# A change to a kernel

A Trainium2 kernel in raw Bass. Each change is traced through the code before it is run; then its result is given, and at the end why.

## The inputs

The reference program's inputs, by name, type and shape:

~~~text
x: float32 [16, 512, 512]
adj: float32 [16, 512, 512]
L0_gnn_router_w: float32 [512, 4]
L0_gnn_router_b: float32 [4]
L0_gnn_expert_w: float32 [4, 512, 512]
L0_gnn_bn_gamma: float32 [4, 512]
L0_gnn_bn_beta: float32 [4, 512]
L1_gnn_Wq: float32 [512, 512]
L1_gnn_Wk: float32 [512, 512]
L1_gnn_Wv: float32 [512, 512]
L1_gnn_Wo: float32 [512, 512]
~~~

## The kernel

This version passes the check below. Parts that the changes do not touch are left out, as marked.

~~~python
from contextlib import ExitStack
import concourse.bass as bass
from concourse import mybir
P = 128
ALU = mybir.AluOpType
ACT = mybir.ActivationFunctionType
AX = mybir.AxisListType
F32 = mybir.dt.float32
F32R = mybir.dt.float32r
U32 = mybir.dt.uint32
B, N, H = 16, 512, 512
NT = N // P
E = 4
HEADS, HD = 16, 32
G = HEADS // NT
J = 4
STEPS = G * NT
EPS = 1e-5
LOWEST = -3.0e38
QSCALE = float(H) ** -0.5 / 2.0
# ... lines 21 to 24 left out
AHEAD = STEPS // 2
O_STEPS = {s: i for s, (kind, i, _) in enumerate(SLOTS) if kind == "o"}
O_ADDED = {s + 1: i for s, i in O_STEPS.items()}
O_NORMED = {s + 2: i for s, i in O_STEPS.items()}
Y_STEPS = {4: 0, 5: 1, 6: 2, 8: 3}
# ... lines 30 to 35 stand in the diff
def f32(ap):
    return ap.bitcast(F32)
def gnn_program(nc, x, adj, router_w, router_b, expert_w, bn_gamma, bn_beta, Wq, Wk, Wv, Wo, out):
    outT_dram = nc.dram_tensor("outT_spill", [B, H, N], F32).ap()
    x1_dram = nc.dram_tensor("x1_spill", [B, N, H], F32).ap()
# ... lines 41 to 44 left out
    with ExitStack() as ctx:
        sems = {}
        def sem(name):
            sems[name] = ctx.enter_context(nc.semaphore(name))
            return sems[name]
        def sb(stack, name, shape, dt=F32):
            return stack.enter_context(nc.sbuf_tensor(name, shape, dt))
        bank = [ctx.enter_context(nc.psum_tensor(f"bank{i}", [P, 512], F32)) for i in range(8)]
        ident = sb(ctx, "ident", [P, P])
# ... lines 54 to 56 left out
        with ExitStack() as l0:
            w_exp = [sb(l0, f"w_exp{p}", [P, E, NT, H], F32R) for p in range(2)]
            raw = [sb(l0, f"w_raw{i}", [P, NT, H]) for i in range(4)]
            w_sel = [sb(l0, f"w_sel{p}", [P, NT, H], F32R) for p in range(2)]
            x_raw = sb(l0, "x_raw", [P, NT, H])
            adj_raw = sb(l0, "adj_raw", [P, NT, N])
            x_part = [sb(l0, f"x_part{p}", [P, NT, H], F32R) for p in range(2)]
            adjT = [sb(l0, f"adjT{p}", [P, NT, N], F32R) for p in range(2)]
            zT = [sb(l0, f"zT{p}", [P, NT, N], F32R) for p in range(2)]
# ... lines 66 to 73 stand in the diff
            index8 = sb(l0, "index8", [1, 8], U32)
            indexf = sb(l0, "indexf", [1, 8])
            expert_no = sb(l0, "expert_no", [1, E])
            onehot_row = sb(l0, "onehot_row", [1, B, E])
            ones_row = sb(l0, "ones_row", [1, P])
            st_bn = sb(l0, "st_bn", [P, NT, 6])
            mv_now = sb(l0, "mv_now", [P, NT, 2])
            mv = sb(l0, "mv", [P, B, NT * 2])
            gb_rows = sb(l0, "gb_rows", [2 * E * NT, P])
            gam_bet = sb(l0, "gam_bet", [P, 2, E, NT])
            onehot = sb(l0, "onehot", [P, B, E])
            ex2 = sb(l0, "ex2", [P, B, NT])
# ... lines 86 to 91 left out
        with ExitStack() as l1:
            wT = {m: [sb(l1, f"w{m}T{p}", [P, NT, H], F32R) for p in range(2)] for m in "kqvo"}
            kp = sb(l1, "kp", [P, 2, J, N], F32R)
            qp = sb(l1, "qp", [P, 2, J, N], F32R)
            xT = [sb(l1, f"xT{p}", [P, NT, N], F32R) for p in range(2)]
# ... lines 97 to 108 left out
            neg_max = sb(l1, "neg_max", [P, 2, J])
            is_512 = sb(l1, "is_512", [P, NT * J])
            live = sb(l1, "live", [P, NT * J])
            inv_sum = sb(l1, "inv_sum", [P, NT * J])
            st_ln = sb(l1, "st_ln", [P, 2, 2, 6])
            mv_ln = sb(l1, "mv_ln", [P, 2, 2, 2])
            veps = sb(l1, "veps", [P, 2, 2, 1])
            rstd = sb(l1, "rstd", [P, 2, 2, 1])
        consts_made = sem("consts_made")
        ident_zero = sem("ident_zero")
        small_in = sem("small_in")
        experts_in = sem("experts_in")
        experts_hi = sem("experts_hi")
        experts_lo = sem("experts_lo")
        raw_in = [sem(f"raw_in{i}") for i in range(4)]
        adj_in = sem("adj_in")
        x_in = sem("x_in")
        adjT_ps = sem("adjT_ps")
        adjT_hi = sem("adjT_hi")
        adjT_lo = sem("adjT_lo")
# ... lines 129 to 136 stand in the diff
        sel_lo = sem("sel_lo")
        z_ps = sem("z_ps")
        z_hi = sem("z_hi")
        z_lo = sem("z_lo")
        outT_ps = sem("outT_ps")
        outT_sb = sem("outT_sb")
        outT_st = sem("outT_st")
        outT_mv = sem("outT_mv")
        outT_kept = sem("outT_kept")
        outT_spilled = sem("outT_spilled")
        onehot_ps = sem("onehot_ps")
        bn_chain = sem("bn_chain")
        bn_pow = sem("bn_pow")
        bn_ready = sem("bn_ready")
        w_ps = sem("w_ps")
        w_hi = sem("w_hi")
        w_lo = sem("w_lo")
# ... lines 154 to 158 left out
        y_sum = sem("y_sum")
# ... lines 160 to 167 left out
        xT_hi = sem("xT_hi")
        xT_lo = sem("xT_lo")
        dense_ps = {m: sem(f"dense_ps_{m}") for m in "kqvo"}
# ... lines 171 to 194 left out
        f_eps = sem("f_eps")
        f_rstd = sem("f_rstd")
# ... lines 197 to 212 stand in the diff
            else:
                count = eng.to_reg(count)
                eng.wait_ge(ident_zero, 1)
                eng.wait_ge(sem, count)
        def layer0_over(eng):
            eng.wait_ge(outT_ps, NT * B)
            eng.wait_ge(outT_sb, NT * B)
            eng.wait_ge(outT_kept, B)
# ... lines 221 to 232 left out
        def _(sp):
            def load0(b):
                wait_apart(sp, adjT_ps, NT * b)
                sp.dma_start(adj_raw[:, :, :], rows(adj, b)).then_inc(adj_in, 16)
                wait_apart(sp, x_lo, b)
                wait_apart(sp, x_hi, b)
                wait_apart(sp, x_added, 3 * b)
                sp.dma_start(x_raw[:, :, :], rows(x, b)).then_inc(x_in, 16)
            def spill_outT(b):
# ... lines 242 to 255 stand in the diff
                spill_outT(b)
            spill_outT(B - 1)
            def load_adj(b, t, reused):
                if reused:
                    wait_apart(sp, s_max, 64 * (b - 1) + J * (12 + t) + J)
                sp.dma_start(adj_sb[:, t, :], row_tile(adj, b, t)).then_inc(adj1_in[t], 16)
            def load_yT(b):
                wait_apart(sp, y_ps, NT * b)
                sp.dma_start(yT[:, :, :], rows(outT_dram, b)).then_inc(yT_in, 16)
            def pack(m, b, g):
                ring = g % 2
                wait_apart(sp, s_ps, 64 * b + 16 * (g - 1))
                wait_apart(sp, stage_lo[m], NT * b + g + 1)
# ... lines 269 to 273 left out
            def spill_x1(b):
                wait_apart(sp, x1_done, NT * b + NT)
                sp.dma_start(rows(x1_dram, b), z[:, :, :]).then_inc(x1_spilled, 16)
            def store_out(b, t):
                wait_apart(sp, f_done, NT * b + t + 1)
                sp.dma_start(row_tile(out, b, t), z[:, t, :]).then_inc(out_stored[t], 16)
            def load_x(b, t):
                sp.dma_start(z[:, t, :], row_tile(x, b, t)).then_inc(x1_x_in[t], 16)
# ... lines 282 to 292 left out
            def batch(b, par, first, last):
                if not last:
                    load_yT(b + 1)
                for s in range(STEPS):
# ... lines 297 to 315 left out
                    if s == 11:
                        if not last:
                            wait_apart(sp, x1_spilled, 16 * (b + 2))
                            wait_apart(sp, xT_ps, NT * (b + 2))
                        sp.dma_start(z[:, :, :], rows(x1_dram, b)).then_inc(x1_back, 16)
# ... lines 321 to 323 left out
            for t in range(NT):
                wait_apart(sp, out_stored[t], 16 * B)
        @block.gpsimd
        def _(pool):
            nc.gpsimd.memset(ident[:, :], 0.0).then_inc(ident_zero, 1)
# ... lines 329 to 332 left out
            nc.gpsimd.memset(inv_n[:, :], 1.0 / N).then_inc(consts_made, 1)
            nc.gpsimd.memset(ones_row[:, :], 1.0).then_inc(consts_made, 1)
            nc.gpsimd.memset(score8[:, :], LOWEST).then_inc(consts_made, 1)
            for e in range(E):
                nc.gpsimd.memset(expert_no[:, e:e + 1], float(e)).then_inc(consts_made, 1)
            def split_x(b):
                pool.wait_ge(x_hi, b + 1)
                need(pool, z_ps, NT * b)
                for t in range(NT):
# ... lines 342 to 348 stand in the diff
                for j in range(J):
                    pool.dma_start(raw[i][j:P - J + j + 1:J, :, :], by_head[j]).then_inc(raw_in[i], 16)
            for i, w in ((2, Wv), (3, Wo)):
                pool.dma_start(raw[i][:, :, :], w.rearrange("(t p) n -> p t n", p=P)).then_inc(raw_in[i], 16)
            with pool.Fori(0, B - 1) as b:
                split_x(b + 1)
            pool.wait_ge(bn_chain, BN_VAR)
# ... lines 356 to 358 left out
            def layer_norm_rstd(which, b, t, mv_sem, eps_sem, rstd_sem):
                wait_apart(pool, mv_sem, NT * b + t + 1)
                nc.gpsimd.tensor_scalar(veps[:, which, t % 2, :], mv_ln[:, which, t % 2, 1:2], EPS, None,
                                        ALU.add).then_inc(eps_sem, 1)
# ... lines 363 to 365 left out
            def softmax_weights(b, g):
# ... lines 367 to 374 left out
                nc.gpsimd.tensor_tensor(live[:, :], live[:, :], is_512[:, :], ALU.mult).then_inc(live_chain, 1)
# ... lines 376 to 395 left out
        def _(pe):
            mm = nc.tensor.matmul
            def transpose_adj(b):
                pe.wait_ge(adj_in, 16 * b + 16)
                need(pe, adjT_lo, NT * b)
                for mt in range(NT):
                    for nt in range(NT):
                        ins = nc.tensor.transpose(adjT_bank[mt][:, nt * P:(nt + 1) * P],
                                                  adj_raw[:, nt, mt * P:(mt + 1) * P], ident[:, :])
                    ins.then_inc(adjT_ps, 1)
            def z_tiles(b):
                pe.wait_ge(x_lo, b + 1)
                for i in range(NT):
                    if i < 2:
                        need(pe, outT_sb, NT * (b - 1) + 3 + i)
                    else:
                        pe.wait_ge(z_lo, NT * b + i - 1)
                    ps = dense0_bank[i % 2]
                    for mt in range(NT):
                        if i == 0:
                            pe.wait_ge(adjT_lo, NT * b + mt + 1)
                        for n, (a, c) in enumerate(PARTS):
                            ins = mm(ps[:, :], x_part[a][:, mt, i * P:(i + 1) * P], adjT[c][:, mt, :],
                                     start=(mt == 0 and n == 0), stop=(mt == NT - 1 and n == 2))
                    ins.then_inc(z_ps, 1)
            def out_tile(b, i):
                if i == 0:
                    pe.wait_ge(sel_lo, b + 1)
                if i < 2:
                    pe.wait_ge(z_lo, NT * b + 3 + i)
                else:
                    pe.wait_ge(outT_sb, NT * b + i - 1)
                if i == 0:
                    pe.wait_ge(z_lo, NT * b + NT)
                ps = dense0_bank[i % 2]
                for ht in range(NT):
                    for n, (a, c) in enumerate(PARTS):
# ... lines 433 to 461 stand in the diff
                z_tiles(b + 1)
# ... lines 463 to 499 stand in the diff
                if kind == "o" and i == 0 and half == 0:
                    pe.wait_ge(oT_lo, NT * b + NT)
                if kind == "v" and half == 0:
                    pe.wait_ge(xT_lo, NT * b + i + 1)
                if kind == "k" and i == 0 and half == 0:
                    pe.wait_ge(xT_lo, NT * b + NT)
                for t in (2 * half, 2 * half + 1):
                    for n, (a, c) in enumerate(PARTS):
# ... lines 508 to 513 left out
                        ins = mm(ps[:, :], w, m, start=(t == 0 and n == 0), stop=(t == NT - 1 and n == 2))
                if half == 1:
                    ins.then_inc(dense_ps[kind], 1)
            def scores(b, s, heads):
# ... lines 518 to 523 left out
                else:
                    pe.wait_ge(s_max, 64 * b + J * s + 1)
# ... lines 526 to 528 left out
            def weigh_v(b, s, par):
# ... lines 530 to 536 left out
                for mt in range(NT):
                    for j in range(J):
                        c = (g * J + j) * HD
                        ins = mm(pv_bank[j * HD:(j + 1) * HD, t * P:(t + 1) * P], v[:, par, mt, c:c + HD],
                                 probT[:, j, mt, :], start=(mt == 0), stop=(mt == NT - 1), skip_group_check=True)
                ins.then_inc(pv_ps, 1)
            def spread_recip(b, g):
                pe.wait_ge(wide_done, G * b + g + 1)
                for t in range(NT):
                    ins = nc.tensor.transpose(t_bank[0][:, t * P:(t + 1) * P],
                                              recip_wide[:, J * t:J * t + J, :].rearrange("p a d -> p (a d)"),
                                              ident[:, :])
                ins.then_inc(r_ps, 1)
            def prob_transpose(b, s, j):
                pe.wait_ge(exp_done, 64 * b + J * s + j + 1)
                for mt in range(NT):
                    ins = nc.tensor.transpose(t_bank[j % 2][:, mt * P:(mt + 1) * P],
                                              prob[:, s % 2, j, mt * P:(mt + 1) * P], ident[:, :])
                ins.then_inc(p_ps, 1)
            def t_bank_freed(n, b, s):
                if n == 0:
                    need(pe, pT_act, 48 * b + 3 * s)
                else:
# ... lines 560 to 575 stand in the diff
                    dense(kind, 0, i, half, dense_bank[s % 2])
            scores(0, 0, (0, 1, 2))
            scores(0, 0, (3,))
            def batch(b, par, first, last):
                reader = [(freed[SLOTS[s][0]], NT * b + SLOTS[s][1] + 1) for s in (STEPS - 2, STEPS - 1)]
                for s in range(STEPS):
                    kind, i, rel = SLOTS[s]
                    there = is_live(s, first, last)
                    other = (s + 1) % 2
# ... lines 585 to 591 left out
                    def dense_half(half):
                        if there:
                            if half == 0:
                                pe.wait_ge(*reader[s % 2])
                            dense(kind, b + rel, i, half, dense_bank[s % 2])
                    next_scores((0, 1, 2))
                    if group_end:
                        t_bank_freed(0, b, s)
# ... lines 600 to 606 stand in the diff
                    next_scores((3,))
                    if s > 0:
                        weigh_v(b, s - 1, par)
                    elif not first:
# ... lines 611 to 615 left out
                    prob_transpose(b, s, 0)
                    t_bank_freed(1, b, s)
# ... lines 618 to 628 stand in the diff
                    pe.wait_ge(pT_act, 48 * b + 3 * s + 1)
                    prob_transpose(b, s, 2)
# ... lines 631 to 649 left out
        def _(act):
            def copy(dst, src, scale=1.0):
                return nc.scalar.activation(dst, src, ACT.Copy, scale=scale)
            def split_x(b):
                act.wait_ge(x_in, 16 * b + 16)
                need(act, z_ps, NT * b)
                copy(x_part[0][:, :, :], x_raw[:, :, :]).then_inc(x_hi, 1)
            def adjT_high(b):
                need(act, z_ps, NT * b)
                for t in range(NT):
                    act.wait_ge(adjT_ps, NT * b + t + 1)
                    copy(adjT[0][:, t, :], adjT_bank[t][:, :]).then_inc(adjT_hi, 1)
            def pick_expert(b, part):
                if part == 0:
                    wait_apart(act, route, 5 * b + 4)
# ... lines 665 to 667 left out
                copy(w_sel[part][:, :, :], src).then_inc(sel_lo if part else sel_hi, 1)
            def z_high(b, t):
                act.wait_ge(z_ps, NT * b + t + 1)
                need(act, outT_ps, NT * b)
                copy(zT[0][:, t, :], dense0_bank[t % 2][:, :]).then_inc(z_hi, 1)
            def z_and_expert(b):
                z_high(b, 0)
                pick_expert(b, 0)
                z_high(b, 1)
# ... lines 677 to 684 stand in the diff
                        need(act, outT_st, NT * b)
                    copy(outT[:, t, :], dense0_bank[t % 2][:, :]).then_inc(outT_sb, 1)
            split_x(0)
            adjT_high(0)
            for e in range(E):
                act.wait_ge(experts_in, 16 * e + 16)
                copy(w_exp[0][:, e, :, :], raw[e][:, :, :]).then_inc(experts_hi, 1)
            act.wait_ge(experts_lo, E)
            z_and_expert(0)
            def batch0(b):
                adjT_high(b + 1)
                split_x(b + 1)
                copy_outT(b)
                z_and_expert(b + 1)
# ... lines 699 to 720 stand in the diff
                act.wait_ge(dense_ps[kind], NT * b + i + 1)
                if kind == "v":
                    need(act, pv_ps, 16 * (b - 1))
                    copy(v[:, par, i, :], ps[:, :]).then_inc(v_done, 1)
                else:
                    need(act, packed[kind], 64 * (NT * b + i))
                    copy(stage[kind][0][:, :], ps[:, :]).then_inc(stage_hi[kind], 1)
            def exp(b, s, j):
# ... lines 729 to 733 left out
                nc.scalar.activation(prob[:, s % 2, j, :], prob[:, s % 2, j, :], ACT.Exp, scale=2.0,
                                     bias=neg_max[:, s % 2, j:j + 1],
                                     accum_out=row_sum[:, g % 2, J * t + j:J * t + j + 1]).then_inc(exp_done, 1)
            def copy_probT(b, s, j):
                act.wait_ge(p_ps, 64 * b + J * s + j + 1)
                copy(probT[:, j, :, :].rearrange("p a n -> p (a n)"), t_bank[j % 2][:, :]).then_inc(pT_act, 1)
            def copy_recip(b, g):
                act.wait_ge(r_ps, G * b + g + 1)
                need(act, oT_lo, G * b + g)
                copy(recip[:, :], t_bank[0][:, :]).then_inc(r_sb, 1)
            def oT_high(b, g):
                act.wait_ge(o_norm, G * b + g + 1)
                if g == 0:
                    need(act, dense_ps["o"], NT * b)
                copy(oT[0][:, g, :], recip[:, :]).then_inc(oT_hi, 1)
            act.wait_ge(bn_ready, 1)
# ... lines 750 to 756 stand in the diff
                exp(0, 0, j)
            def batch(b, par, first, last):
                for s in range(STEPS):
                    nb, ns = (b, s + 1) if s + 1 < STEPS else (b + 1, 0)
                    ahead = not (last and ns == 0)
                    group_end = s % NT == 0 and not (first and s == 0)
                    gb, gg = (b, s // NT - 1) if s > 0 else (b - 1, G - 1)
# ... lines 764 to 770 stand in the diff
                        oT_high(b if s else b - 1, OT_STEPS[s])
                    if ahead:
# ... lines 773 to 779 stand in the diff
                        dense_out(s, b + rel, 1 - par)
                    if ahead:
# ... lines 782 to 790 left out
        def _(dve):
            tt = nc.vector.tensor_tensor
            def low(dst, ps, hi):
# ... lines 794 to 800 stand in the diff
                    tt(x_sum[:, :], x_sum[:, :], x_raw[:, t, :], ALU.add).then_inc(x_added, 1)
            def adjT_low(b):
                need(dve, z_ps, NT * b)
# ... lines 804 to 813 stand in the diff
                tt(score8[:, 0:E], score_bank[0:1, 0:E], rb[:, :], ALU.add).then_inc(route, 1)
                wait_apart(dve, route, n + 1)
                nc.vector.max(best8[:, :], score8[:, :]).then_inc(route, 1)
                wait_apart(dve, route, n + 2)
                wait_apart(dve, sel_lo, b)
                nc.vector.max_index(index8[:, :], best8[:, :], score8[:, :]).then_inc(route, 1)
                dve.wait_ge(route, n + 3)
                nc.vector.tensor_copy(indexf[:, :], index8[:, :]).then_inc(route, 1)
                dve.wait_ge(route, n + 4)
                nc.vector.tensor_scalar(onehot_row[:, bass.ds(b, 1), :].rearrange("p o e -> p (o e)"),
                                        expert_no[:, :], indexf[:, 0:1], None, ALU.is_equal).then_inc(route, 1)
            def z_low(b):
                need(dve, outT_ps, NT * b)
                for t in range(NT):
                    dve.wait_ge(z_hi, NT * b + t + 1)
                    low(zT[1][:, t, :], dense0_bank[t % 2][:, :], zT[0][:, t, :]).then_inc(z_lo, 1)
            def out_stats(b, t):
                dve.wait_ge(outT_sb, NT * b + t + 1)
                nc.vector.bn_stats(st_bn[:, t, :], outT[:, t, :]).then_inc(outT_st, 1)
                wait_apart(dve, outT_st, NT * b + t + 1)
                if t == 0:
                    wait_apart(dve, outT_kept, b)
                nc.vector.bn_aggr(mv_now[:, t, :], st_bn[:, t, :]).then_inc(outT_mv, 1)
            def keep_stats(b):
                dve.wait_ge(outT_mv, NT * b + NT)
# ... lines 839 to 848 stand in the diff
                tt(w_exp[1][:, e, :, :], raw[e][:, :, :], f32(w_exp[0][:, e, :, :]), ALU.subtract).then_inc(experts_lo, 1)
            z_low(0)
            def batch0(b):
# ... lines 852 to 859 stand in the diff
                keep_stats(b)
                z_low(b + 1)
# ... lines 862 to 887 stand in the diff
            for src, dst in ((mean_b, sum1), (ex2[:, :, :], sum2)):
                link(tt(prod_e, src.rearrange("p b (o t) -> p o t b", o=1).broadcast_to(wide), pick_e, ALU.mult))
                link(nc.vector.tensor_reduce(dst[:, :, :], prod_e, AX.X, ALU.add))
                link(tt(dst[:, :, :], dst[:, :, :],
                        inv_cnt[:, :].rearrange("p (e o) -> p e o", o=1).broadcast_to([P, E, NT]), ALU.mult))
            link(tt(scale_e[:, :, :], sum1[:, :, :], sum1[:, :, :], ALU.mult))
            link(tt(sum2[:, :, :], sum2[:, :, :], scale_e[:, :, :], ALU.subtract))
# ... lines 895 to 897 left out
            link(tt(scale_e[:, :, :], sum2[:, :, :], gam_bet[:, 0, :, :], ALU.mult))
            link(tt(bias_e[:, :, :], sum1[:, :, :], scale_e[:, :, :], ALU.mult))
            link(tt(bias_e[:, :, :], gam_bet[:, 1, :, :], bias_e[:, :, :], ALU.subtract))
            wide = [P, B, NT, E]
            pick_b = onehot[:, :, :].rearrange("p b (o e) -> p b o e", o=1).broadcast_to(wide)
            prod_b = prod[:, :].rearrange("p (b t e) -> p b t e", b=B, t=NT)
# ... lines 904 to 920 stand in the diff
                wait_apart(dve, st_sem, NT * b + t + 1)
                nc.vector.bn_aggr(mv_ln[:, which, t % 2, :], st_ln[:, which, t % 2, :]).then_inc(mv_sem, 1)
            def normalise(which, b, t, rstd_sem, done_sem):
# ... lines 924 to 940 stand in the diff
                dve.wait_ge(stage_hi[kind], NT * b + i + 1)
                low(stage[kind][1][:, :], dense_bank[s % 2][:, :], stage[kind][0][:, :]).then_inc(stage_lo[kind], 1)
            def bias_and_max(b, s, heads):
                g, t = s // NT, s % NT
                if heads[0] == 0:
                    dve.wait_ge(adj1_in[t], 16 * b + 16)
                    need(dve, p_ps, 64 * b + J * (s - 1))
                    if t == 0:
                        need(dve, live_chain, 3 * (G * b + g - 1))
                for j in heads:
                    wait_apart(dve, s_ps, 64 * b + J * s + j + 1)
                    nc.vector.tensor_tensor_reduce(prob[:, s % 2, j, :], s_bank[j][:, :], adj_sb[:, t, :], 1.0, LOWEST,
                                                   ALU.add, ALU.max,
                                                   row_max[:, g % 2, J * t + j:J * t + j + 1]).then_inc(s_max, 1)
            def negate_max(b, s):
                g, t = s // NT, s % NT
                dve.wait_ge(s_max, 64 * b + J * s + J)
                need(dve, exp_done, 64 * b + J * (s - 1))
                nc.vector.tensor_scalar(neg_max[:, s % 2, :], row_max[:, g % 2, J * t:J * t + J], -2.0, None,
                                        ALU.mult).then_inc(neg_done, 1)
            def copy_probT(b, s, j):
                dve.wait_ge(p_ps, 64 * b + J * s + j + 1)
                nc.vector.tensor_copy(probT[:, j, :, :].rearrange("p a n -> p (a n)"),
                                      t_bank[j % 2][:, :]).then_inc(pT_dve, 1)
            def inverse_sum(b, g):
# ... lines 966 to 970 left out
                nc.vector.tensor_tensor(is_512[:, :], live[:, :], inv_sum[:, :], ALU.mult).then_inc(inv_half, 1)
                dve.wait_ge(inv_half, 2 * (G * b + g) + 2)
                nc.vector.tensor_tensor(inv_sum[:, :], inv_sum[:, :], is_512[:, :], ALU.subtract).then_inc(inv_done, 1)
            def weigh(b, g):
                dve.wait_ge(r_sb, G * b + g + 1)
                dve.wait_ge(pv_ps, 16 * b + NT * g + NT)
                tt(recip[:, :], pv_bank[:, :], recip[:, :], ALU.mult).then_inc(o_norm, 1)
            def oT_low(b, g):
                dve.wait_ge(oT_hi, G * b + g + 1)
                low(oT[1][:, g, :], recip[:, :], oT[0][:, g, :]).then_inc(oT_lo, 1)
            def add_residual(b, t, ps):
                dve.wait_ge(x1_back, 16 * b + 16)
                dve.wait_ge(dense_ps["o"], NT * b + t + 1)
                tt(z[:, t, :], ps[:, :], z[:, t, :], ALU.add).then_inc(f_sum, 1)
            def out_stats1(b, t):
                norm_stats(1, b, t, f_sum, f_st, f_mv, f_rstd)
# ... lines 987 to 999 stand in the diff
            bias_and_max(0, 0, (0, 1, 2))
            bias_and_max(0, 0, (3,))
            negate_max(0, 0)
            def batch(b, par, first, last):
                for s in range(STEPS):
# ... lines 1005 to 1025 left out
                    if kind == "o" and there:
                        add_residual(b - 1, i, dense_bank[(s - 1) % 2])
                        out_stats1(b - 1, i)
                    if s in O_NORMED and not first:
                        out_norm(b - 1, O_NORMED[s])
# ... lines 1031 to 1037 stand in the diff
                        weigh(gb, gg)
# ... lines 1039 to 1048 stand in the diff
            oT_low(B - 1, G - 1)
            for t in range(NT):
                add_residual(B - 1, t, dense_bank[t % 2])
# ... lines 1052 to 1057 stand in the diff
    import numpy as _np
    import concourse.bacc as _bacc
# ... lines 1060 to 1072 left out
~~~

## The check

Each version is built for the chip and then run in the instruction-level simulator with its race detector on. The run must end, and the outputs must be finite and agree with the reference within bounds. A version can fail by a data race, a semaphore race, a deadlock, NaN or inf, wrong values, a read of memory that it has not written, or a refusal by the build. The simulator fills memory that was never written with NaN and refuses most reads of bytes that still belong to an earlier tile.

## Change 1, to the kernel above

~~~diff
--- before.py
+++ after.py
@@ -30,6 +30,7 @@
 Y_NORMED = {s + 1: i for s, i in Y_STEPS.items()}
 XT_EARLY, XT_MIDDLE = {8: 0, 9: 1}, {9: 2, 10: 3}
 OT_STEPS = {0: 3, 6: 0, 8: 1, 12: 2}
+W_WITH_OUT = [range(i * NT, (i + 1) * NT) for i in range(NT)]
 def need(eng, sem, count):
     if not isinstance(count, int) or count > 0:
         eng.wait_ge(sem, count)
@@ -66,8 +67,9 @@
             outT = sb(l0, "outT", [P, NT, N])
             x_sum = sb(l0, "x_sum", [P, H])
             inv_n = sb(l0, "inv_n", [P, 1])
-            x_mean = sb(l0, "x_mean", [P, NT])
-            rw = sb(l0, "rw", [P, NT, E])
+            rw = sb(l0, "rw", [P, H, E])
+            x_rw = sb(l0, "x_rw", [P, H])
+            score_part = sb(l0, "score_part", [P, E])
             rb = sb(l0, "rb", [1, E])
             score8 = sb(l0, "score8", [1, 8])
             best8 = sb(l0, "best8", [1, 8])
@@ -129,8 +131,7 @@
         x_hi = sem("x_hi")
         x_lo = sem("x_lo")
         x_added = sem("x_added")
-        mean_ps = sem("mean_ps")
-        mean_sb = sem("mean_sb")
+        scored = sem("scored")
         score_ps = sem("score_ps")
         route = sem("route")
         sel_hi = sem("sel_hi")
@@ -197,16 +198,17 @@
         f_done = sem("f_done")
         out_stored = [sem(f"out_stored{t}") for t in range(NT)]
         freed = {"k": stage_lo["k"], "q": stage_lo["q"], "v": v_done, "o": f_sum}
-        adjT_bank, dense0_bank, mean_bank, score_bank = bank[0:4], bank[4:6], bank[6], bank[7]
+        adjT_bank, dense0_bank, onehot_bank, score_bank = bank[0:4], bank[4:6], bank[6], bank[7]
         s_bank = (bank[0], bank[1], bank[2], bank[0])
         dense_bank = (bank[3], bank[7])
         t_bank, pv_bank = bank[4:6], bank[6]
         def by_feature(ps):
             return ps[:, :].rearrange("p (h n) -> p h n", n=P)
-        def y_bank(t):
-            return dense_bank[(next(s for s, i in Y_STEPS.items() if i == t) + 1) % 2]
-        def xT_bank(t):
-            return dense_bank[t % 2]
+        first_y_bank = (bank[0], bank[1], bank[2], bank[3])
+        first_xT_bank = (bank[4], bank[5], bank[6], bank[7])
+        y_bank = {t: dense_bank[(s + 1) % 2] for s, t in Y_STEPS.items()}
+        xT_bank = {t: dense_bank[s % 2] for s, t in XT_EARLY.items()}
+        xT_bank.update({t: dense_bank[(s + 1) % 2] for s, t in XT_MIDDLE.items()})
         def wait_apart(eng, sem, count):
             if isinstance(count, int):
                 need(eng, sem, count)
@@ -242,14 +244,15 @@
                 wait_apart(sp, outT_sb, NT * b + NT)
                 sp.dma_start(rows(outT_dram, b), outT[:, :, :]).then_inc(outT_spilled, 16)
             load0(0)
+            sp.dma_start(rw[:, :, :].rearrange("p h e -> p (h e)"),
+                         router_w.rearrange("(o h) e -> o (h e)", o=1).broadcast_to([P, H * E])).then_inc(small_in, 16)
+            sp.dma_start(rb[:, :], router_b.rearrange("(o e) -> o e", o=1)).then_inc(small_in, 16)
             for e in range(E):
                 sp.dma_start(raw[e][:, :, :], expert_w[e].rearrange("(t p) n -> p t n", p=P)).then_inc(experts_in, 16)
-            sp.dma_start(rw[:, :, :], router_w.rearrange("(t p) e -> p t e", p=P)).then_inc(small_in, 16)
-            sp.dma_start(rb[:, :], router_b.rearrange("(o e) -> o e", o=1)).then_inc(small_in, 16)
+            load0(1)
             for n, w in enumerate((bn_gamma, bn_beta)):
                 sp.dma_start(gb_rows[n * E * NT:(n + 1) * E * NT, :],
                              w.rearrange("e (t p) -> (e t) p", p=P)).then_inc(small_in, 16)
-            load0(1)
             spill_outT(0)
             with sp.Fori(1, B - 1) as b:
                 load0(b + 1)
@@ -342,7 +345,6 @@
                     ins = nc.gpsimd.tensor_tensor(x_part[1][:, t, :], x_raw[:, t, :], f32(x_part[0][:, t, :]),
                                                   ALU.subtract)
                 ins.then_inc(x_lo, 1)
-            split_x(0)
             pool.wait_ge(experts_lo, E)
             for i, w in enumerate((Wk, Wq)):
                 by_head = w.rearrange("(t j d) n -> j d t n", j=J, d=HD)
@@ -433,29 +435,28 @@
                         ins = mm(ps[:, :], w_sel[a][:, ht, i * P:(i + 1) * P], zT[c][:, ht, :],
                                  start=(ht == 0 and n == 0), stop=(ht == NT - 1 and n == 2))
                 ins.then_inc(outT_ps, 1)
-            def x_mean_product(b):
-                pe.wait_ge(x_added, 3 * b + 3)
-                need(pe, mean_sb, b)
-                for t in range(NT):
-                    ins = mm(mean_bank[:, t:t + 1], x_sum[:, t * P:(t + 1) * P], inv_n[:, :], start=True, stop=True)
-                ins.then_inc(mean_ps, 1)
             def score_product(b):
-                pe.wait_ge(mean_sb, b + 1)
+                pe.wait_ge(scored, E * b + E)
                 need(pe, route, 5 * b)
-                for t in range(NT):
-                    ins = mm(score_bank[0:1, 0:E], x_mean[:, t:t + 1], rw[:, t, :], start=(t == 0), stop=(t == NT - 1))
-                ins.then_inc(score_ps, 1)
+                mm(score_bank[0:1, 0:E], inv_n[:, :], score_part[:, :], start=True, stop=True).then_inc(score_ps, 1)
+            def weight_transpose(n):
+                i, ht = n // NT, n % NT
+                if ht == 0:
+                    pe.wait_ge(raw_in[i], 16 * (J if i < 2 else 1))
+                if n >= NT:
+                    pe.wait_ge(w_lo, n - NT + 1)
+                for dt in range(NT):
+                    ins = nc.tensor.transpose(bank[n % NT][:, dt * P:(dt + 1) * P],
+                                              raw[i][:, dt, ht * P:(ht + 1) * P], ident[:, :])
+                ins.then_inc(w_ps, 1)
             pe.wait_ge(consts_made, 5 + E)
-            pe.wait_ge(small_in, 16 * 4)
             transpose_adj(0)
-            x_mean_product(0)
             score_product(0)
             z_tiles(0)
             def batch0(b):
                 transpose_adj(b + 1)
                 out_tile(b, 0)
                 out_tile(b, 1)
-                x_mean_product(b + 1)
                 out_tile(b, 2)
                 score_product(b + 1)
                 out_tile(b, 3)
@@ -463,37 +464,25 @@
             batch0(0)
             with pe.Fori(1, B - 1) as b:
                 batch0(b)
+            pe.wait_ge(small_in, 16 * 4)
+            pe.wait_ge(route, 5 * B)
+            nc.tensor.transpose(onehot_bank[:, B * E:B * E + 2 * E * NT], gb_rows[:, :], ident[0:2 * E * NT, 0:2 * E * NT])
+            mm(onehot_bank[:, 0:B * E], ones_row[:, :], onehot_row[:, :, :].rearrange("p b e -> p (b e)"),
+               start=True, stop=True).then_inc(onehot_ps, 1)
             for i in range(NT):
+                for n in W_WITH_OUT[i]:
+                    weight_transpose(n)
                 out_tile(B - 1, i)
-            pe.wait_ge(route, 5 * B)
-            pe.wait_ge(mean_sb, B)
-            nc.tensor.transpose(mean_bank[:, B * E:B * E + 2 * E * NT], gb_rows[:, :], ident[0:2 * E * NT, 0:2 * E * NT])
-            mm(mean_bank[:, 0:B * E], ones_row[:, :], onehot_row[:, :, :].rearrange("p b e -> p (b e)"),
-               start=True, stop=True).then_inc(onehot_ps, 1)
-            pe.wait_ge(outT_sb, NT * B)
-            pe.wait_ge(z_lo, NT * B)
-            pe.wait_ge(adjT_lo, NT * B)
-            pe.wait_ge(bn_chain, 2)
-            for n in range(4 * NT):
-                i, ht = n // NT, n % NT
-                if ht == 0:
-                    pe.wait_ge(raw_in[i], 16 * (J if i < 2 else 1))
-                if n >= 8:
-                    pe.wait_ge(w_lo, n - 7)
-                for dt in range(NT):
-                    ins = nc.tensor.transpose(bank[n % 8][:, dt * P:(dt + 1) * P],
-                                              raw[i][:, dt, ht * P:(ht + 1) * P], ident[:, :])
-                ins.then_inc(w_ps, 1)
-            def y_rows(b, t):
+            def y_rows(b, t, ps):
                 pe.wait_ge(yT_relu, NT * b + NT)
                 for kt in range(NT):
-                    ins = nc.tensor.transpose(y_bank(t)[:, kt * P:(kt + 1) * P],
+                    ins = nc.tensor.transpose(ps[:, kt * P:(kt + 1) * P],
                                               yT[:, kt, t * P:(t + 1) * P], ident[:, :])
                 ins.then_inc(y_ps, 1)
-            def x1_transpose(b, t):
+            def x1_transpose(b, t, ps):
                 pe.wait_ge(x1_done, NT * b + t + 1)
                 for ht in range(NT):
-                    ins = nc.tensor.transpose(xT_bank(t)[:, ht * P:(ht + 1) * P],
+                    ins = nc.tensor.transpose(ps[:, ht * P:(ht + 1) * P],
                                               z[:, t, ht * P:(ht + 1) * P], ident[:, :])
                 ins.then_inc(xT_ps, 1)
             def dense(kind, b, i, half, ps):
@@ -560,16 +549,17 @@
                     need(pe, pT_dve, 16 * b + s)
             pe.wait_ge(w_lo, 4 * NT)
             for t in range(NT):
-                need(pe, y_sum, t)
-                y_rows(0, t)
-            pe.wait_ge(y_sum, NT)
-            for t in range(NT):
-                need(pe, xT_lo, t - 1)
-                x1_transpose(0, t)
+                y_rows(0, t, first_y_bank[t])
+            pe.wait_ge(outT_sb, NT * B)
+            pe.wait_ge(bn_chain, BN_BANK)
+            for t in range(NT):
+                x1_transpose(0, t, first_xT_bank[t])
             for s in range(AHEAD, STEPS):
                 kind, i, _ = SLOTS[s]
-                if s < AHEAD + 2:
-                    pe.wait_ge(xT_lo, NT - 1 + s - AHEAD)
+                if s == AHEAD:
+                    pe.wait_ge(y_sum, NT)
+                elif s == AHEAD + 1:
+                    pe.wait_ge(xT_lo, NT)
                 else:
                     pe.wait_ge(freed[SLOTS[s - 2][0]], SLOTS[s - 2][1] + 1)
                 for half in range(2):
@@ -600,7 +590,7 @@
                         spread_recip(b if s else b - 1, s // NT - 1 if s else G - 1)
                     if s in XT_EARLY and not last:
                         pe.wait_ge(*reader[s % 2])
-                        x1_transpose(b + 1, XT_EARLY[s])
+                        x1_transpose(b + 1, XT_EARLY[s], dense_bank[s % 2])
                         reader[s % 2] = (xT_lo, NT * (b + 1) + XT_EARLY[s] + 1)
                     if not late:
                         dense_half(0)
@@ -618,11 +608,11 @@
                     prob_transpose(b, s, 1)
                     if s in Y_STEPS and not last:
                         pe.wait_ge(*reader[other])
-                        y_rows(b + 1, Y_STEPS[s])
+                        y_rows(b + 1, Y_STEPS[s], dense_bank[other])
                         reader[other] = (y_sum, NT * (b + 1) + Y_STEPS[s] + 1)
                     if s in XT_MIDDLE and not last:
                         pe.wait_ge(*reader[other])
-                        x1_transpose(b + 1, XT_MIDDLE[s])
+                        x1_transpose(b + 1, XT_MIDDLE[s], dense_bank[other])
                         reader[other] = (xT_lo, NT * (b + 1) + XT_MIDDLE[s] + 1)
                     if not late:
                         dense_half(1)
@@ -677,8 +667,8 @@
                 pick_expert(b, 1)
                 z_high(b, 2)
                 z_high(b, 3)
-            def copy_outT(b):
-                for t in range(NT):
+            def copy_outT(b, tiles=range(NT)):
+                for t in tiles:
                     act.wait_ge(outT_ps, NT * b + t + 1)
                     if t == 0:
                         need(act, outT_spilled, 16 * b)
@@ -699,22 +689,25 @@
             batch0(0)
             with act.Fori(1, B - 1) as b:
                 batch0(b)
-            copy_outT(B - 1)
+            act.wait_ge(sel_hi, B)
+            act.wait_ge(sel_lo, B)
+            for i in range(NT):
+                for n in W_WITH_OUT[i]:
+                    m, ht = "kqvo"[n // NT], n % NT
+                    act.wait_ge(w_ps, n + 1)
+                    copy(wT[m][0][:, ht, :], bank[n % NT][:, :], QSCALE if m == "q" else 1.0).then_inc(w_hi, 1)
+                copy_outT(B - 1, (i,))
             layer0_over(act)
-            for n in range(4 * NT):
-                m, ht = "kqvo"[n // NT], n % NT
-                act.wait_ge(w_ps, n + 1)
-                copy(wT[m][0][:, ht, :], bank[n % 8][:, :], QSCALE if m == "q" else 1.0).then_inc(w_hi, 1)
             def relu_yT(b, t):
                 if t == 0:
                     act.wait_ge(yT_in, 16 * b + 16)
                 nc.scalar.activation(yT[:, t, :], yT[:, t, :], ACT.Relu,
                                      bias=bn_bias[:, bass.ds(b, 1), t:t + 1].rearrange("p o c -> p (o c)"),
                                      scale=bn_scale[:, bass.ds(b, 1), t:t + 1].rearrange("p o c -> p (o c)")).then_inc(yT_relu, 1)
-            def xT_high(b, t):
+            def xT_high(b, t, ps):
                 act.wait_ge(xT_ps, NT * b + t + 1)
                 need(act, dense_ps["q"], NT * b)
-                copy(xT[0][:, :, t * P:(t + 1) * P], by_feature(xT_bank(t))).then_inc(xT_hi, 1)
+                copy(xT[0][:, :, t * P:(t + 1) * P], by_feature(ps)).then_inc(xT_hi, 1)
             def dense_out(s, b, par):
                 kind, i, _ = SLOTS[s]
                 ps = dense_bank[s % 2]
@@ -750,7 +743,7 @@
             for t in range(NT):
                 relu_yT(0, t)
             for t in range(NT):
-                xT_high(0, t)
+                xT_high(0, t, first_xT_bank[t])
             for s in range(AHEAD, STEPS):
                 dense_out(s, 0, 0)
             for j in range(J):
@@ -764,7 +757,7 @@
                     if group_end:
                         copy_recip(gb, gg)
                     if s in XT_EARLY and not last:
-                        xT_high(b + 1, XT_EARLY[s])
+                        xT_high(b + 1, XT_EARLY[s], xT_bank[XT_EARLY[s]])
                     copy_probT(b, s, 0)
                     copy_probT(b, s, 1)
                     if s in OT_STEPS and not (first and s == 0):
@@ -773,7 +766,7 @@
                         exp(nb, ns, 0)
                         exp(nb, ns, 1)
                     if s in XT_MIDDLE and not last:
-                        xT_high(b + 1, XT_MIDDLE[s])
+                        xT_high(b + 1, XT_MIDDLE[s], xT_bank[XT_MIDDLE[s]])
                     copy_probT(b, s, 2)
                     kind, i, rel = SLOTS[s]
                     if kind != "o" and is_live(s, first, last):
@@ -794,7 +787,6 @@
                 return tt(dst, ps, f32(hi), ALU.subtract)
             def sum_x(b):
                 dve.wait_ge(x_in, 16 * b + 16)
-                need(dve, mean_ps, b)
                 tt(x_sum[:, :], x_raw[:, 0, :], x_raw[:, 1, :], ALU.add).then_inc(x_added, 1)
                 for t in (2, 3):
                     dve.wait_ge(x_added, 3 * b + t - 1)
@@ -804,10 +796,12 @@
                 for t in range(NT):
                     dve.wait_ge(adjT_hi, NT * b + t + 1)
                     low(adjT[1][:, t, :], adjT_bank[t][:, :], adjT[0][:, t, :]).then_inc(adjT_lo, 1)
-            def mean_copy(b):
-                dve.wait_ge(mean_ps, b + 1)
+            def score(b):
                 need(dve, score_ps, b)
-                nc.vector.tensor_copy(x_mean[:, :], mean_bank[:, 0:NT]).then_inc(mean_sb, 1)
+                for e in range(E):
+                    wait_apart(dve, x_added, 3 * b + 3)
+                    nc.vector.tensor_tensor_reduce(x_rw[:, :], x_sum[:, :], rw[:, :, e], 1.0, 0.0, ALU.mult, ALU.add,
+                                                   score_part[:, e:e + 1]).then_inc(scored, 1)
             def pick(b):
                 n = 5 * b
                 dve.wait_ge(score_ps, b + 1)
@@ -839,10 +833,12 @@
                 nc.vector.tensor_copy(mv[:, bass.ds(b, 1), :].rearrange("p o c -> p (o c)"),
                                       mv_now[:, :, :].rearrange("p t c -> p (t c)")).then_inc(outT_kept, 1)
             dve.wait_ge(consts_made, 5 + E)
+            adjT_low(0)
+            dve.wait_ge(x_hi, 1)
+            tt(x_part[1][:, :, :], x_raw[:, :, :], f32(x_part[0][:, :, :]), ALU.subtract).then_inc(x_lo, 1)
             sum_x(0)
-            adjT_low(0)
-            dve.wait_ge(small_in, 16 * 4)
-            mean_copy(0)
+            dve.wait_ge(small_in, 16 * 2)
+            score(0)
             pick(0)
             for e in range(E):
                 dve.wait_ge(experts_hi, e + 1)
@@ -852,8 +848,8 @@
                 adjT_low(b + 1)
                 sum_x(b + 1)
                 out_stats(b, 0)
+                score(b + 1)
                 out_stats(b, 1)
-                mean_copy(b + 1)
                 out_stats(b, 2)
                 pick(b + 1)
                 out_stats(b, 3)
@@ -862,26 +858,38 @@
             batch0(0)
             with dve.Fori(1, B - 1) as b:
                 batch0(b)
-            for t in range(NT):
-                out_stats(B - 1, t)
-            keep_stats(B - 1)
+            def weight_low(n):
+                m, ht = "kqvo"[n // NT], n % NT
+                dve.wait_ge(w_hi, n + 1)
+                if m == "q":
+                    ins = nc.vector.scalar_tensor_tensor(out=wT[m][1][:, ht, :], in0=bank[n % NT][:, :], scalar=QSCALE,
+                                                         in1=f32(wT[m][0][:, ht, :]), op0=ALU.mult, op1=ALU.subtract)
+                else:
+                    ins = low(wT[m][1][:, ht, :], bank[n % NT][:, :], wT[m][0][:, ht, :])
+                ins.then_inc(w_lo, 1)
             chain = [0]
             def link(ins):
                 chain[0] += 1
                 ins.then_inc(bn_chain, 1)
                 dve.wait_ge(bn_chain, chain[0])
-            mean_b = mv[:, :, :].rearrange("p b (t c) -> p b t c", c=2)[:, :, :, 0]
-            var_b = mv[:, :, :].rearrange("p b (t c) -> p b t c", c=2)[:, :, :, 1]
             dve.wait_ge(onehot_ps, 1)
-            dve.wait_ge(outT_kept, B)
-            link(nc.vector.tensor_copy(onehot[:, :, :].rearrange("p b e -> p (b e)"), mean_bank[:, 0:B * E]))
+            link(nc.vector.tensor_copy(onehot[:, :, :].rearrange("p b e -> p (b e)"), onehot_bank[:, 0:B * E]))
             link(nc.vector.tensor_copy(gam_bet[:, :, :, :].rearrange("p n e t -> p (n e t)"),
-                                       mean_bank[:, B * E:B * E + 2 * E * NT]))
-            link(tt(ex2[:, :, :], mean_b, mean_b, ALU.mult))
-            link(tt(ex2[:, :, :], ex2[:, :, :], var_b, ALU.add))
+                                       onehot_bank[:, B * E:B * E + 2 * E * NT]))
+            assert chain[0] == BN_BANK
             link(nc.vector.tensor_reduce(inv_cnt[:, :], onehot[:, :, :].rearrange("p b e -> p e b"), AX.X, ALU.add))
             link(nc.vector.tensor_scalar(inv_cnt[:, :], inv_cnt[:, :], 1.0 / N, None, ALU.max))
             link(nc.vector.reciprocal(inv_cnt[:, :], inv_cnt[:, :]))
+            for i in range(NT):
+                for n in W_WITH_OUT[i]:
+                    weight_low(n)
+                out_stats(B - 1, i)
+            keep_stats(B - 1)
+            mean_b = mv[:, :, :].rearrange("p b (t c) -> p b t c", c=2)[:, :, :, 0]
+            var_b = mv[:, :, :].rearrange("p b (t c) -> p b t c", c=2)[:, :, :, 1]
+            dve.wait_ge(outT_kept, B)
+            link(tt(ex2[:, :, :], mean_b, mean_b, ALU.mult))
+            link(tt(ex2[:, :, :], ex2[:, :, :], var_b, ALU.add))
             wide = [P, E, NT, B]
             pick_e = onehot[:, :, :].rearrange("p b (e o) -> p e o b", o=1).broadcast_to(wide)
             prod_e = prod[:, :].rearrange("p (e t b) -> p e t b", e=E, t=NT)
@@ -904,17 +912,9 @@
             for src, dst in ((scale_e, bn_scale), (bias_e, bn_bias)):
                 link(tt(prod_b, src[:, :, :].rearrange("p e (o t) -> p o t e", o=1).broadcast_to(wide), pick_b, ALU.mult))
                 link(nc.vector.tensor_reduce(dst[:, :, :], prod_b, AX.X, ALU.add))
+            dve.wait_ge(bn_chain, chain[0])
             nc.vector.memset(veps[:, :, :, :], 1.0).then_inc(bn_ready, 1)
             layer0_over(dve)
-            for n in range(4 * NT):
-                m, ht = "kqvo"[n // NT], n % NT
-                dve.wait_ge(w_hi, n + 1)
-                if m == "q":
-                    ins = nc.vector.scalar_tensor_tensor(out=wT[m][1][:, ht, :], in0=bank[n % 8][:, :], scalar=QSCALE,
-                                                         in1=f32(wT[m][0][:, ht, :]), op0=ALU.mult, op1=ALU.subtract)
-                else:
-                    ins = low(wT[m][1][:, ht, :], bank[n % 8][:, :], wT[m][0][:, ht, :])
-                ins.then_inc(w_lo, 1)
             def norm_stats(which, b, t, sum_sem, st_sem, mv_sem, rstd_sem):
                 dve.wait_ge(sum_sem, NT * b + t + 1)
                 nc.vector.bn_stats(st_ln[:, which, t % 2, :], z[:, t, :]).then_inc(st_sem, 1)
@@ -924,17 +924,17 @@
                 dve.wait_ge(rstd_sem, NT * b + t + 1)
                 nc.vector.tensor_scalar(z[:, t, :], z[:, t, :], mv_ln[:, which, t % 2, 0:1],
                                         rstd[:, which, t % 2, 0:1], ALU.subtract, ALU.mult).then_inc(done_sem, 1)
-            def add_y(b, t):
+            def add_y(b, t, ps):
                 dve.wait_ge(x1_x_in[t], 16 * b + 16)
                 dve.wait_ge(y_ps, NT * b + t + 1)
-                tt(z[:, t, :], y_bank(t)[:, :], z[:, t, :], ALU.add).then_inc(y_sum, 1)
+                tt(z[:, t, :], ps[:, :], z[:, t, :], ALU.add).then_inc(y_sum, 1)
             def x1_stats(b, t):
                 norm_stats(0, b, t, y_sum, y_st, y_mv, y_rstd)
             def x1_norm(b, t):
                 normalise(0, b, t, y_rstd, x1_done)
-            def xT_low(b, t):
+            def xT_low(b, t, ps):
                 dve.wait_ge(xT_hi, NT * b + t + 1)
-                low(xT[1][:, :, t * P:(t + 1) * P], by_feature(xT_bank(t)),
+                low(xT[1][:, :, t * P:(t + 1) * P], by_feature(ps),
                     xT[0][:, :, t * P:(t + 1) * P]).then_inc(xT_lo, 1)
             def stage_low(s, b):
                 kind, i, _ = SLOTS[s]
@@ -987,13 +987,13 @@
             def out_norm(b, t):
                 normalise(1, b, t, f_rstd, f_done)
             for t in range(NT):
-                add_y(0, t)
+                add_y(0, t, first_y_bank[t])
                 x1_stats(0, t)
                 if t > 0:
                     x1_norm(0, t - 1)
             x1_norm(0, NT - 1)
             for t in range(NT):
-                xT_low(0, t)
+                xT_low(0, t, first_xT_bank[t])
             for s in range(AHEAD, STEPS):
                 if SLOTS[s][0] != "v":
                     stage_low(s, 0)
@@ -1031,7 +1031,7 @@
                     if s in Y_NORMED and not last:
                         x1_norm(b + 1, Y_NORMED[s])
                     if s in XT_EARLY and not last:
-                        xT_low(b + 1, XT_EARLY[s])
+                        xT_low(b + 1, XT_EARLY[s], xT_bank[XT_EARLY[s]])
                     if s > 1 and s - 1 in OT_STEPS:
                         oT_low(b, OT_STEPS[s - 1])
                     if group_end:
@@ -1039,10 +1039,10 @@
                     if s == 0 and not first:
                         oT_low(b - 1, OT_STEPS[s])
                     if s in Y_STEPS and not last:
-                        add_y(b + 1, Y_STEPS[s])
+                        add_y(b + 1, Y_STEPS[s], y_bank[Y_STEPS[s]])
                         x1_stats(b + 1, Y_STEPS[s])
                     if s in XT_MIDDLE and not last:
-                        xT_low(b + 1, XT_MIDDLE[s])
+                        xT_low(b + 1, XT_MIDDLE[s], xT_bank[XT_MIDDLE[s]])
             iterations(dve, batch)
             copy_probT(B - 1, STEPS - 1, 3)
             weigh(B - 1, G - 1)
@@ -1052,6 +1052,7 @@
                 out_stats1(B - 1, t)
                 out_norm(B - 1, t)
 BN_VAR = 16
+BN_BANK = 2
 _INS = ["x", "adj", "L0_gnn_router_w", "L0_gnn_router_b", "L0_gnn_expert_w", "L0_gnn_bn_gamma", "L0_gnn_bn_beta",
         "L1_gnn_Wq", "L1_gnn_Wk", "L1_gnn_Wv", "L1_gnn_Wo"]
 def kernel(**inputs):
~~~

### Trace

1. Hunks in order.
 - W_WITH_OUT = four ranges of four weight tiles.
 - x_mean goes; rw becomes [P,H,E]; x_rw and score_part are new.
 - mean_ps and mean_sb become scored.
 - Bank 6 is renamed onehot_bank; first_y_bank = banks 0-3, first_xT_bank = banks 4-7; y_bank and xT_bank become dicts.
 - SP order: rw and rb before the experts, load0(1) before gb_rows.
 - Pool loses split_x(0).
 - PE: score_product from score_part; weight_transpose moves among the last out_tiles, over banks n % 4.
 - ACT and DVE: weight copies move likewise; DVE gains the first x split and score; the BN chain is reordered.
 - Prologue banks and the dense waits change; BN_BANK = 2.

2. Router arithmetic. `score_part[p,e]` = sum over h of x_sum[p,h]·rw[p,h,e]. rw holds router_w on every partition through the broadcast DMA, and flat index h·4+e matches `rw[:, :, e]`. `mm(score_bank[0:1, 0:E], inv_n, score_part)` has K=128, M=1, N=4, and sums over partitions times 1/N. The old order (mean, then product) gives the same value up to rounding. The ttr operands are SBUF F32 [P,512] twice, in the same quadrant, with accumulator [P,1].

3. Lifetimes of x_sum and score_part. Is x_sum overwritten while score still reads it, now that `need(dve, mean_ps, b)` is gone? DVE order is sum_x(b+1), score(b+1), pick(b+1), sum_x(b+2). pick(b) waits `score_ps, b + 1`, and score_product(b) waits `scored, E*b + E`, so all four readers are complete by then. score_part: score(b) needs score_ps >= b, which is matmul b-1 complete. For b=0, 1 and 15 the scored targets are 4, 8 and 64, exactly the totals after each batch.

4. `x_rw` is written four times per batch with no wait between the writes that orders them, and nothing reads it. All four are DVE writes of one shape. The Trainium skill's VectorE page says the next op, unless it is not held, does not start until the pipe empties, as a start gap and not a visibility fence, and its hazard concerns reads. With no reader, no value can go wrong; whether a strict detector objects to same-queue write-after-write is a residual risk.

5. First x split. DVE: `dve.wait_ge(x_hi, 1)`, then x_part[1] = x_raw - x_part[0], x_lo = 1. x_hi follows ACT's wait on x_in, so x_raw has landed. x_lo now has two incrementers: can Pool's reach first? Pool's split_x(1) waits x_hi >= 2, hence x_in >= 32, hence load0(1), which waits x_lo >= 1. The two are therefore in sequence. After its constants Pool waits for experts_lo, which DVE raises later, needing nothing from Pool but those constants.

6. small_in. SP issues rw, rb (32), then experts, then load0(1), then two gb DMAs (64). DVE waits `small_in, 16 * 2`. Could gb increments meet it? load0(1) waits adjT_ps 4, x_lo 1, x_hi 1 and x_added 3, and DVE raises x_lo and x_added before its small_in wait. No wait therefore proves rw landed before gb is issued, and the DMA page says completion is not FIFO per issuing engine. On silicon this is an aliasing exposure. Four experts of 1 MiB and load0(1)'s 2 MiB lie between, so reaching 32 early requires 8 KiB-per-partition rw to lag behind them.
 The shape equals `act.wait_ge(experts_in, 16 * e + 16)`, where four unordered SP DMAs share one semaphore and the version with that line passed this very check. That is evidence about the detector, not about hardware; the point remains an open risk for C.

7. Startup cycles. PE: transpose_adj(0), score_product(0). DVE: adjT_low(0), split, sum_x, small_in 32, score, pick. SP's rw and rb come straight after load0(0), so they need nothing from DVE. gb needs load0(1), which needs only the early DVE work. PE's small_in 64 comes after batch loops. No cycle appears.

8. Weight tiles in PSUM. n=0..3 write banks 0-3 with no wait of their own. The last users are adjT copies; z_tiles(B-1) made PE wait adjT_lo up to NT*B, and DVE's low copy follows ACT's. For n=4, w_lo >= 1; n=7 needs 4; n=15 needs 12: each equals the previous tile of its bank. out_tiles use banks 4 and 5, so they are disjoint.

9. Interleave. PE i: four transposes, out_tile(15,i). ACT i: four copies, outT copy i. DVE i: four lows, out_stats(15,i). out_tile(15,2) waits outT_sb 61, given by ACT i=0. n=8 waits w_lo 5, given by DVE i=1, whose earlier out_stats(15,0) needs only outT copy 0. DVE first waits onehot_ps, issued by PE before the weights; PE's route 80 came from pick(15) inside the last batch. The order advances.

10. SBUF overlay. wT is 4·2·8 KiB = 64 KiB, first in l1; w_exp is 2·32 KiB = 64 KiB, first in l0. If the two stacks share a base, wT covers exactly w_exp. Its last readers are pick_expert(15); `act.wait_ge(sel_hi, B)` and `sel_lo` precede ACT's writes, and DVE's follow w_hi. raw (32 KiB) lies under kp and qp, packed only after stage_lo, past w_lo 16.
 rw and x_rw push the BN scratch up by about 10 KiB; what l1 places there (lines 97 to 108) and layer0_over's tail are left out, so that overlap is not decided here.

11. BN chain. Links: 2 (BN_BANK), 3 for the count, 2 for ex2, 6 in the loop, 2 more, then the omitted lines. Before the change the count at the loop was also 7, so BN_VAR = 16 is unmoved. mean and var are read after outT_kept = B.

12. Prologue banks. y_rows uses banks 0-3 after `w_lo, 4 * NT`. x1_transpose uses banks 4-7: 4 and 5 are closed by outT_sb 64 plus z_lo, 6 by bn_chain 2, 7 by route 80. Dense s=8 in bank 3 waits y_sum 4; s=9 in bank 7 waits xT_lo 4. Is s=8 short of xT? dense waits per kind (`v`: i+1, first `k`: 4); SLOTS is left out, but XT_EARLY at 8 fits v first. scores (banks 0-2) and t_bank (4, 5) follow those same waits.

13. Steady banks. y_bank gives (s+1)%2, matching `dense_bank[other]`; xT_bank gives 8→0, 9→1, 9→0, 10→1, the old t % 2. ACT and DVE use the same dicts, so producers and readers agree.

14. Weighing. No certain fault was found. Step 6 is the strongest doubt (C), then step 10's hidden overlap and step 4 (B). The riskiest new access is ACT's early wT write over w_exp, closed by `act.wait_ge(sel_lo, B)`. A pass is forecast.

Verdict before the run: it passes the check (chance of passing: 71 in 100).

### Result

The version failed with a semaphore race.

~~~text
SemaphoreRace: Activation (I-6529) waits for semaphore $103 experts_in >= 16, which can be met by SP (I-56) (incremented it to 16) and also by SP (I-59) (incremented it to 64): on hardware the wait may pass after either.
~~~

## Trying a fix

Activation's `act.wait_ge(experts_in, 16 * e + 16)` at e=0 needs 16. Four SP expert DMAs add 16 each; likely I-56 is e=0 (to 16) and I-59 is e=3 (to 64). No SP wait parts them, and I-59 is ordered after neither the wait nor I-56's increment. The wait is old; the change issues rw and rb before the experts, likely exposing the shared count. Step 6 took the old pass as evidence. Waiting once for `16 * E` leaves no increment uncounted, with no new semaphore. The same slip is DVE's new `small_in, 16 * 2`: both gb DMAs follow load0(1), none of whose waits follows it. SP waiting for `scored` at E puts them after DVE's wait.

~~~diff
--- before.py
+++ after.py
@@ -251,4 +251,5 @@
                 sp.dma_start(raw[e][:, :, :], expert_w[e].rearrange("(t p) n -> p t n", p=P)).then_inc(experts_in, 16)
             load0(1)
+            sp.wait_ge(scored, E)
             for n, w in enumerate((bn_gamma, bn_beta)):
                 sp.dma_start(gb_rows[n * E * NT:(n + 1) * E * NT, :],
@@ -677,6 +678,6 @@
             split_x(0)
             adjT_high(0)
+            act.wait_ge(experts_in, 16 * E)
             for e in range(E):
-                act.wait_ge(experts_in, 16 * e + 16)
                 copy(w_exp[0][:, e, :, :], raw[e][:, :, :]).then_inc(experts_hi, 1)
             act.wait_ge(experts_lo, E)
~~~

The expert wait now counts all 64 increments, so none can race it. The gb DMAs follow `scored` 4, which DVE raises only after its `small_in` wait; PE's later 64 counts all four. No cycle appears: score(0) needs x, rw and rb, all issued earlier. Later `scored` increments follow score_ps, hence the first four. Space and counts stay unchanged. Remaining doubts are the four x_rw writes and the hidden SBUF overlap near the BN scratch. Chance of passing: 72 in 100.

The patched version failed with a data race.

~~~text
RaceCondition: Single-core race (core 0)
WRITE(x_rw) without proper synchronization with prior op WRITE(x_rw) which is DVE instruction #9, but this WRITE is only synchronized with DVE instructions through #8.
Prior Instruction I-8168 : DVE TENSOR_TENSOR_REDUCE wait:S[x_added]>=3 out=[dt.float32@x_rw_set:[[512, 128], [1, 512]], dt.float32@score_part_set:[[4, 128], [1, 1]]] in=[dt.float32@x_sum_set:[[512, 128], [1, 512]], dt.float32@rw_set:[[2048, 128], [4, 512]], 0, 1] isa_opcode=174 verify=True op_name=TENSOR_TENSOR_REDUCE rd1_en=True subdim=0 shape=CustomDveShape.TTSS imm2=0.0 row=1 perf_max=0 stateful=False 
[cut]
~~~

### A second try, on top of the first

The run no longer reports the `experts_in` race; a second fault, which it likely hid, now shows: trace step 4's doubt. Counting DVE's printed work, adjT_low(0) is #1 to #4, the split #5, sum_x(0) #6 to #8, and score(0) at e=0 #9, which is I-8168. The next `tensor_tensor_reduce` writes all of x_rw again, but its only wait, `x_added` at 3, proves instructions through #8. The change's `score` sets this off. The message is cut before its second instruction. The repair must order each write after the last one: wait for `scored` at `E * b + e`, which the previous write raises. Four x_rw rows would also do, for more space.

~~~diff
--- before.py
+++ after.py
@@ -802,4 +802,5 @@
                 for e in range(E):
                     wait_apart(dve, x_added, 3 * b + 3)
+                    wait_apart(dve, scored, E * b + e)
                     nc.vector.tensor_tensor_reduce(x_rw[:, :], x_sum[:, :], rw[:, :, e], 1.0, 0.0, ALU.mult, ALU.add,
                                                    score_part[:, e:e + 1]).then_inc(scored, 1)
~~~

Before write e of batch b, exactly `E * b + e` earlier score writes have raised `scored`, so each is proved complete, across batches too; at zero the wait drops out. The waits look back only within DVE, so no cycle arises, and later increments follow the waits in DVE order. Inside the loop `wait_apart` takes a register count, as `route` already does. No space is added. The hidden SBUF overlap near the BN scratch remains the chief doubt. Chance of passing: 77 in 100.

The patched version passed the check.

The pass confirms that the waits on `experts_in` and `scored` clear both messages; the patched version was not run on a chip. The `small_in` hunk was never tested alone. The wait on `scored` in `score` serves the check alone: `x_rw` is new with the change and nothing reads it, so no value depends on the order of its writes. The other two waits close counts that a chip can meet early, but add more order than needed: ACT's first expert copy now waits for all four loads, and the gb DMAs for score(0). A semaphore per expert would let each copy wait for its own load alone.

## Why change 1 failed

These expert waits also stand in the passing kernel. There PE ran `pe.wait_ge(small_in, 16 * 4)` before `transpose_adj(0)`, and SP issued the `small_in` DMAs after the experts. ACT reaches its expert waits through `adjT_high(0)`, which waits `adjT_ps`, so all four had landed first. By the DMA page this also holds on the chip: `rw` was split over 128 partitions, so likely 16 engines, and its strongly ordered increments follow the experts' writes on each. The change moves that wait behind the batch loops as well as issuing `rw` and `rb` earlier.

By the same page, DMAs in flight that share a semaphore let a later one's early engine completions fill the count; it reports stale data on trn2, so ACT could copy part of `raw[0]` too early (not run).

The second fault is one of the check's own rule: it asks for proven order between two writes of the same SBUF bytes, even on one engine and with no reader.

The trace in hindsight. Step 6 went wrong. It named `act.wait_ge(experts_in, 16 * e + 16)` as four unordered SP DMAs on one semaphore, then excused it because the line had passed the check. It assumed the line's surroundings were unchanged. The diff deletes `pe.wait_ge(small_in, 16 * 4)` just above `transpose_adj(0)`. Following ACT backwards from `adjT_high(0)` through `adjT_ps` to that wait, and noting the old SP order, would have shown the lost guard. Step 7 saw that wait now come after the loops but tested it only for cycles.

Step 6's own doubt about `small_in` at 32 was sound, though no message names it; the patched version holds the gb DMAs until `scored` reaches 4. Step 4's doubt about the `x_rw` writes was borne out by the second run. It was right that no value is read from them, but it left the objection as a residual risk.

To carry over. When a change moves or deletes a wait, or reorders DMA issue, re-examine unchanged waits on a semaphore that several DMAs raise: check that all of them have landed before the wait, or that each increment that the wait does not count is ordered after the wait or after the increments that it counts. Trace whether the removed wait gave that order. To pass this check, repeated writes of an SBUF scratch tile need proven order too, even where nothing reads it.
